# FFN second layer: both halves of the split w2 held in one tile and streamed by one 512-column matmul, with the second half of the bank added on the Vector engine

A Trainium2 kernel in raw Bass, reviewed for correctness before it was run.

## The reference

~~~python
import numpy as np
import jax
import jax.numpy as jnp
def _softmax(x, axis=-1):
    return jax.nn.softmax(x, axis=axis)
def _gelu(x):
    return jax.nn.gelu(x, approximate=True)
def _silu(x):
    return jax.nn.silu(x)
def _sigmoid(x):
    return jax.nn.sigmoid(x)
def _layernorm(x, axis=-1, eps=1e-05):
    m = jnp.mean(x, axis=axis, keepdims=True)
    v = jnp.var(x, axis=axis, keepdims=True)
    return (x - m) / jnp.sqrt(v + eps)
def _scatter_add(tgt, idx, src, axis=0):
    return tgt.at[idx].add(src)
def _segment_sum(src, seg, n):
    return jax.ops.segment_sum(src, seg, n)
kernel_name = 'mk_flamingo_gated_d1_seqx_r4_f8da83'
def setup_inputs(seed: int=0):
    np.random.seed(seed)
    _w = jnp.asarray
    def _rec_inputs():
        import jax
        import jax.numpy as jnp
        _rk = jax.random.key(seed)
        x = 7.22e-05 + 1 * jax.random.normal(jax.random.fold_in(_rk, 1), (64, 128, 256), jnp.float32)
        _lenS = 128 - jax.random.randint(jax.random.fold_in(_rk, 7), (64,), 0, max(1, 128 // 4) + 1, jnp.int32)
        _lenS2 = 128 - jax.random.randint(jax.random.fold_in(_rk, 8), (64,), 0, max(1, 128 // 4) + 1, jnp.int32)
        _ctx_1024P = jax.random.normal(jax.random.fold_in(_rk, 11), (64, 16, 256), jnp.float32)
        _ctx_1024c = jax.random.dirichlet(jax.random.fold_in(_rk, 511), 0.3 * jnp.ones((16,), jnp.float32), (64, 128))
        _ctx_1024t = jnp.einsum('bsk,bkd->bsd', _ctx_1024c, _ctx_1024P)
        _ctx_1024t = _ctx_1024t * jax.lax.rsqrt(jnp.mean(jnp.square(_ctx_1024t)) + 1e-12) * 0.953939
        ctx_1024 = 4.13588e-05 + 0.999923 * (_ctx_1024t + 0.3 * jax.random.normal(jax.random.fold_in(_rk, 611), (64, 128, 256), jnp.float32))
        _g = jax.random.normal(jax.random.fold_in(_rk, 9001), (2, 1), jnp.float32)
        _g = jnp.sign(_g) * jnp.maximum(jnp.abs(_g), 1.0) + (_g == 0) * 1.0
        g_xattn = _g[0]
        g_ffn = _g[1]
        return (x, ctx_1024, g_xattn, g_ffn)
    x, ctx_1024, g_xattn, g_ffn = _rec_inputs()
    def _L0_xattn_setup():
        import jax, jax.numpy as jnp
        import numpy as np
        NUM_HEADS = 16
        key = jax.random.key(seed)
        kq, kk, kv = jax.random.split(key, 3)
        B, S, E = (4, 512, 256)
        Q = jax.random.normal(kq, (B, S, E), dtype=jnp.float32)
        K = jax.random.normal(kk, (B, S, E), dtype=jnp.float32)
        V = jax.random.normal(kv, (B, S, E), dtype=jnp.float32)
        return {'Q': Q, 'K': K, 'V': V}
    _L0_xattn_all = _L0_xattn_setup()
    _L0_xattn_in = {k: v for k, v in _L0_xattn_all.items() if k in ()}
    del _L0_xattn_all
    def _L0_ffn_setup():
        import jax, jax.numpy as jnp
        import numpy as np
        N_BLOCKS = 16
        BLOCK = 64
        TOP_K = N_BLOCKS // 4
        key = jax.random.key(seed)
        ks = jax.random.split(key, 7)
        D, H = (256, 1024)
        s = lambda k, shape, scale: jax.random.normal(k, shape, dtype=jnp.float32) * scale
        return {'x': s(ks[0], (4, 1024, D), 1.0), 'w_router': s(ks[1], (D, N_BLOCKS), 0.03), 'b_router': s(ks[2], (N_BLOCKS,), 0.01), 'w1': s(ks[3], (H, D), 0.03), 'b1': s(ks[4], (H,), 0.01), 'w2': s(ks[5], (D, H), 0.03), 'b2': s(ks[6], (D,), 0.01)}
    _L0_ffn_all = _L0_ffn_setup()
    _L0_ffn_in = {k: v for k, v in _L0_ffn_all.items() if k in ('w_router', 'b_router', 'w1', 'b1', 'w2', 'b2')}
    del _L0_ffn_all
    return {'x': x, 'ctx_1024': ctx_1024, 'g_xattn': g_xattn, 'g_ffn': g_ffn, 'L0_ffn_w_router': _L0_ffn_in['w_router'], 'L0_ffn_b_router': _L0_ffn_in['b_router'], 'L0_ffn_w1': _L0_ffn_in['w1'], 'L0_ffn_b1': _L0_ffn_in['b1'], 'L0_ffn_w2': _L0_ffn_in['w2'], 'L0_ffn_b2': _L0_ffn_in['b2']}
def reference(x, ctx_1024, g_xattn, g_ffn, L0_ffn_w_router, L0_ffn_b_router, L0_ffn_w1, L0_ffn_b1, L0_ffn_w2, L0_ffn_b2):
    import jax
    import jax.numpy as jnp
    def _L0_xattn_ref(Q, K, V):
        import jax, jax.numpy as jnp
        import numpy as np
        NUM_HEADS = 16
        B, S, E = Q.shape
        H = NUM_HEADS
        d_k = E // H
        q = Q.reshape(B, S, H, d_k).transpose(0, 2, 1, 3)
        k = K.reshape(B, S, H, d_k).transpose(0, 2, 1, 3)
        v = V.reshape(B, S, H, d_k).transpose(0, 2, 1, 3)
        scale = 1.0 / np.sqrt(d_k).astype(np.float32)
        scores = jnp.einsum('bhqd,bhkd->bhqk', q, k) * scale
        causal_mask = jnp.tril(jnp.ones((S, S), dtype=bool))
        scores = jnp.where(causal_mask, scores, jnp.finfo(scores.dtype).min)
        attn = jax.nn.softmax(scores, axis=-1)
        out = jnp.einsum('bhqk,bhkd->bhqd', attn, v)
        return out.transpose(0, 2, 1, 3).reshape(B, S, E)
    def _L0_ffn_ref(x, w_router, b_router, w1, b1, w2, b2):
        import jax, jax.numpy as jnp
        import numpy as np
        N_BLOCKS = 16
        BLOCK = 64
        TOP_K = N_BLOCKS // 4
        orig_shape = x.shape
        D = orig_shape[-1]
        xf = x.reshape(-1, D)
        prob = jax.nn.softmax(xf @ w_router + b_router, axis=-1)
        _, idx = jax.lax.top_k(prob, TOP_K)
        mask = (idx[:, :, None] == jnp.arange(N_BLOCKS)[None, None, :]).any(axis=1)
        mask = mask.astype(x.dtype)
        w1b = w1.reshape(N_BLOCKS, BLOCK, D)
        b1b = b1.reshape(N_BLOCKS, BLOCK)
        w2b = jnp.transpose(w2.reshape(D, N_BLOCKS, BLOCK), (1, 2, 0))
        h = jax.nn.relu(jnp.einsum('nd,ebd->neb', xf, w1b) + b1b[None])
        y = jnp.einsum('neb,ebd,ne->nd', h, w2b, mask)
        y = y + b2[None, :]
        return y.reshape(orig_shape)
    x = x + jnp.tanh(g_xattn[0]) * _L0_xattn_ref(_layernorm(x, axis=-1), ctx_1024, ctx_1024)
    x = x + jnp.tanh(g_ffn[0]) * _L0_ffn_ref(_layernorm(x, axis=-1), L0_ffn_w_router, L0_ffn_b_router, L0_ffn_w1, L0_ffn_b1, L0_ffn_w2, L0_ffn_b2)
    return x
_drawn_inputs = setup_inputs
def setup_inputs(seed=0):
    import zlib
    import numpy as np
    out = dict(_drawn_inputs(seed))
    spreads = {}
    factors = {'L0_ffn_b_router': 3.368, 'L0_ffn_b1': 22.703, 'L0_ffn_b2': 7.084}
    for name, (base, spread) in spreads.items():
        noise = np.random.default_rng([zlib.crc32(name.encode()), seed]).standard_normal(out[name].shape)
        drawn = base * np.exp(spread * noise) if base else spread * noise
        out[name] = jnp.asarray(drawn.astype(out[name].dtype))
    for name, factor in factors.items():
        out[name] = (out[name] * factor).astype(out[name].dtype)
    return out
~~~

## The kernel before

This version passed the check below.

Parts that the change does not touch are left out, as marked.

~~~python
from contextlib import ExitStack
import numpy as np
import concourse.bass as bass
from concourse import mybir
ALU = mybir.AluOpType
ACT = mybir.ActivationFunctionType
F32 = mybir.dt.float32
F32R = mybir.dt.float32r
BF16 = mybir.dt.bfloat16
U16 = mybir.dt.uint16
AX_X = mybir.AxisListType.X
P = 128
HEADS = 16
BANKS, BANK = 8, 512
PAIR = 2
PAD = 32
BLOCKS, TOP_K = 16, 4
LN_EPS = 1e-5
NEG = -(2.0 ** 122)
EXP_LOW = -87.33
TAKEN = -(2.0 ** 100)
FILLER = 1.0e30
MAX_LAG = 2
KEYS_BY_PE = 7
ONE_HIGH = 0x3F80
X_AHEAD, C_AHEAD = 8, 4
FFN_LAG = 5
WARM = 16
OUT_LAG = 7
def build(nc, A_x, A_ctx, A_g_xattn, A_g_ffn, A_w_router, A_b_router, A_w1T, A_b1, A_w2T, A_b2, out):
    N, S, D = A_x.shape
    HID = A_w1T.shape[1]
    HD = D // HEADS
    BLOCK = HID // BLOCKS
    KC = D // P
    HC = HID // P
    PAIRS = N // PAIR
    PIECES, PC = HC // 2, 2
    TOKS = PAIR * S
    UNITS = BLOCK // HC
    U = P // PAD
    HB = HEADS // U
    MAX_COL, LEVEL_COL, LEVELS = HD, HD + 1, U - 1
    RIDE_COL = LEVEL_COL + LEVELS
    SCALE = float(HD) ** -0.5
    HALF = S // 2
    WIDTH = HALF + S
    assert S == P and N % PAIR == 0 and HB * S == BANK and HC == 8 and BLOCKS * UNITS == P and RIDE_COL < PAD
    ctx = ExitStack()
    with ctx:
        def sb(name, shape, dt):
            return ctx.enter_context(nc.sbuf_tensor(name, shape, dt))
        def sem(name):
            return ctx.enter_context(nc.semaphore(name))
        score_banks = ctx.enter_context(nc.psum_tensor("score_banks", [P, U, BANK], F32))
        banks = [None] * U + [ctx.enter_context(nc.psum_tensor(f"bank{i}", [P, BANK], F32)) for i in range(U, BANKS)]
        ident = sb("ident", [P, P], F32)
        ident16 = sb("ident16", [P, P], BF16)
        triangle = sb("triangle", [P, P], BF16)
        place = sb("place", [P, U * (P + PAD)], BF16)
        tri = sb("tri", [P, HB, PAD], BF16)
        half_power = sb("half_power", [P, 2], F32)
        minus_one = sb("minus_one", [P, 1], F32)
        scratch = sb("scratch", [P, 1], F32)
        gates = sb("gates", [P, 2], F32)
        tanh_g = sb("tanh_g", [P, 2], F32)
        b2_all = sb("b2_all", [P, D], F32)
        gated_b2 = sb("gated_b2", [P, D], F32)
        br_rows = sb("br_rows", [P, 1], F32)
        adding = sb("adding", [P, PAIR, PAD], F32)
        w_router = sb("w_router", [P, KC, PAD], F32)
        w1_high = sb("w1_high", [P, KC, HC, P], F32R)
        w1_low = sb("w1_low", [P, KC, HC, P], F32R)
        w2_high = sb("w2_high", [P, HC, D], F32R)
        w2_low = sb("w2_low", [P, HC, D], F32R)
        b1_cols = sb("b1_cols", [P, HC], F32)
        w1_stage = sb("w1_stage", [P, KC, BLOCKS, HC, UNITS], F32)
        XS, CS, QS, VS, TS, GS = 12, 4, 2, 5, 3, 8
        x_in = sb("x_in", [P, XS, D], F32)
        c_in = sb("c_in", [P, CS, D], F32)
        stats1 = sb("stats1", [P, 2, 6], F32)
        mv = sb("mv", [P, 2, 2, 2], F32)
        ve = sb("ve", [P, 2, 2], F32)
        rstd = sb("rstd", [P, 2, 2], F32)
        q_pad = sb("q_pad", [P, QS, HEADS, PAD], F32)
        v_pad = sb("v_pad", [P, VS, HEADS, PAD], F32)
        qT = sb("qT", [P, TS, BANK], F32)
        kT = sb("kT", [P, TS, BANK], F32)
        q_parts = sb("q_parts", [P, 2, 2, HEADS, PAD], U16)
        qT_parts = sb("qT_parts", [P, 2, 2, BANK], U16)
        k_parts = sb("k_parts", [P, 2, 2, HEADS, PAD], U16)
        kT_parts = sb("kT_parts", [P, 2, 2, BANK], U16)
        weights = sb("weights", [P, 2, HEADS, S], F32)
        oT = sb("oT", [P, 2, BANK], F32)
        gain = sb("gain", [P, 2, HEADS], F32)
        att = sb("att", [P, D], F32)
        x2 = sb("x2", [P, 2, D], F32)
        stats2 = sb("stats2", [P, 2, 6], F32)
        xn = sb("xn", [P, 2, D], F32)
        x2_b2 = sb("x2_b2", [P, GS, D], F32)
        xT = sb("xT", [P, KC, PAIR, S], F32)
        xT_high = sb("xT_high", [P, 2, KC, PAIR, S], F32R)
        xT_low = sb("xT_low", [P, 2, KC, PAIR, S], F32R)
        xn_parts = sb("xn_parts", [P, 2, 2, D], U16)
        xT_parts = sb("xT_parts", [P, 2, 2, KC, S], U16)
        logitT = sb("logitT", [P, S], F32)
        logit_top = sb("logit_top", [P, PAIR, 8], F32)
        clipped = sb("clipped", [P, PAIR, BLOCKS], F32)
        found = sb("found", [P, PAIR, 8 - TOP_K + 8], F32)
        marked = sb("marked", [P, PAIR, BLOCKS], F32)
        used = sb("used", [P, PAIR, BLOCKS, UNITS], BF16)
        used_all = sb("used_all", [P, 2, TOKS], BF16)
        hid = sb("hid", [P, 4, PC, TOKS], F32)
        w2_stage = hid[:].rearrange("p s c n -> p (s c n)").rearrange("p (c n) -> p c n", c=HC)
        h_high = sb("h_high", [P, 2, HC, TOKS], F32R)
        h_low = sb("h_low", [P, 2, HC, TOKS], F32R)
        y_out = sb("y_out", [P, 2, 2, D], F32)
        x_first_landed, c_first_landed = sem("x_first_landed"), sem("c_first_landed")
        x_landed = [sem(f"x_landed{i}") for i in range(XS // PAIR)]
        c_landed = [sem(f"c_landed{i}") for i in range(CS // PAIR)]
        gates_landed, small_landed = sem("gates_landed"), sem("small_landed")
        b1_landed, br_landed = sem("b1_landed"), sem("br_landed")
        w_landed, W_LOADS = [sem(f"w_landed{i}") for i in range(2)], (1, HC)
        max_landed = [sem(f"max_landed{i}") for i in range(TS)]
        q_spread = [sem(f"q_spread{i}") for i in range(2)]
        x_spread = [sem(f"x_spread{i}") for i in range(2)]
        k_spread = [sem(f"k_spread{i}") for i in range(2)]
        y_stored = [sem(f"y_stored{i}") for i in range(2)]
        q_turned, k_turned, scored, rescored = (sem(n) for n in ("q_turned", "k_turned", "scored", "rescored"))
        attended, att_turned, x_turned = sem("attended"), sem("att_turned"), sem("x_turned")
        routed, route_turned, used_turned = sem("routed"), sem("route_turned"), sem("used_turned")
        hidden_made, ffn_made = sem("hidden_made"), sem("ffn_made")
        q_copied, k_copied, exp_done = sem("q_copied"), sem("k_copied"), sem("exp_done")
        att_copied, x_copied, xT_high_made = sem("att_copied"), sem("x_copied"), sem("xT_high_made")
        hid_clipped, w_high_made = sem("hid_clipped"), sem("w_high_made")
        route_copied, used_made, tanh_done = (sem(n) for n in ("route_copied", "used_made", "tanh_done"))
        tri_made = sem("tri_made")
        numbers_set, filler_set = sem("numbers_set"), sem("filler_set")
        q_zeroed, q_levels_set, place_zeroed, place_made = (sem(n) for n in (
            "q_zeroed", "q_levels_set", "place_zeroed", "place_made"))
        x_stats, x_mean, qn_made = sem("x_stats"), sem("x_mean"), sem("qn_made")
        max_found, router_zeroed = sem("max_found"), sem("router_zeroed")
        recip_done, att_made, x2_made = (sem(n) for n in ("recip_done", "att_made", "x2_made"))
        x2_stats, x2_mean, xn_made = sem("x2_stats"), sem("x2_mean"), sem("xn_made")
        ve_made = sem("ve_made")
        xT_low_made, hid_made, y_made = (sem(n) for n in ("xT_low_made", "hid_made", "y_made"))
        top_found, clipped_made, clipped_found, marked_made = (sem(n) for n in (
            "top_found", "clipped_made", "clipped_found", "marked_made"))
        w_low_also_made = sem("w_low_also_made")
        gated_b2_made, adding_made = sem("gated_b2_made"), sem("adding_made")
        ident16_zeroed, ident16_made, ident_zeroed, ident_made = (sem(n) for n in (
            "ident16_zeroed", "ident16_made", "ident_zeroed", "ident_made"))
        triangle_zeroed, triangle_made = sem("triangle_zeroed"), sem("triangle_made")
        v_zeroed, v_ones_set, v_levels_set = sem("v_zeroed"), sem("v_ones_set"), sem("v_levels_set")
        rstd_made = sem("rstd_made")
        v_made, weighted, x2_b2_made = (sem(n) for n in ("v_made", "weighted", "x2_b2_made"))
        parts_zeroed, parts_ones_set, parts_levels_set, k_parts_made = (sem(n) for n in (
            "parts_zeroed", "parts_ones_set", "parts_levels_set", "k_parts_made"))
        x_parts_made = sem("x_parts_made")
        q_parts_zeroed, q_parts_made = sem("q_parts_zeroed"), sem("q_parts_made")
        w_low_made, h_low_made = sem("w_low_made"), sem("h_low_made")
        HID_BANK, OUT_BANK, M0, M1 = 4, 5, 6, 7
        QUERIES_BY_PE = OUT_LAG + 2
        TURNS_BY_PE = 6
        def q_early(b):
            return b < QUERIES_BY_PE
        def k_early(b):
            return b < KEYS_BY_PE
        TAIL_TILE, TAIL_PIECE = N - OUT_LAG + 2, 2 * (N - FFN_LAG + 1)
        assert TAIL_TILE % 2 == 1 and TAIL_PIECE % 2 == 0
        def out_bank(b):
            return score_banks[:, 0] if b >= TAIL_TILE and b % 2 == 1 else banks[OUT_BANK][:]
        def hid_bank(n):
            return score_banks[:, 1] if n >= TAIL_PIECE and n % 2 == 1 else banks[HID_BANK][:]
        def landed(b):
            return b // PAIR
        def hidden_pair(i):
            p, half = divmod(i - FFN_LAG, 2)
            return (p, 2 * half) if 0 <= p < PAIRS else (None, None)
        def out_tile(i):
            return i - OUT_LAG if 0 <= i - OUT_LAG < N else None
        def router_pair(i):
            b = i - 3
            return b // PAIR if 0 <= b < N and b % PAIR == PAIR - 1 else None
        def used_pair(i):
            return router_pair(i - 1)
        FIRST, LAST = -5, N - 1 + OUT_LAG + 1
        def root_of_x(b):
            return b - 4 - FIRST
        def root_of_x2(b):
            return b + 2 - FIRST
        def x_by_pe(b):
            return b < TURNS_BY_PE or b >= N - 2
        ITERATIONS = range(FIRST, LAST + 1)
        def w_piece(n):
            turn = n % 4
            if n < 4:
                k, e = turn // 2, slice(turn % 2 * BLOCKS // 2, (turn % 2 + 1) * BLOCKS // 2)
                high, low = (t[:, k].rearrange("p c (e r) -> p e c r", e=BLOCKS)[:, e] for t in (w1_high, w1_low))
                return 0, w1_stage[:, k, e], high, low
            c = slice(turn * 2, turn * 2 + 2)
            return 1, w2_stage[:, c], w2_high[:, c], w2_low[:, c]
        def pieces_of(i):
            return {0: (0, 1), 1: (2, 3), 2: (4, 5), 3: (6,), 4: (7,)}.get(i, ())
        W_LOW_BY_POOL = (0, 2, 4)
        block = ctx.enter_context(nc.Block())
        @block.tensor
        def _(pe):
            def q_transposed(b):
                pe.wait_ge(qn_made, b + 1)
                if b >= MAX_LAG:
                    pe.wait_ge(max_found, b - MAX_LAG + 1)
                if b >= 1:
                    pe.wait_ge(q_copied, b)
                for r in range(HB):
                    turned = pe.transpose(banks[OUT_BANK][:, r * S:(r + 1) * S],
                                          q_pad[:, b % QS, r * U:(r + 1) * U].rearrange("p h d -> p (h d)"), ident[:])
                turned.then_inc(q_turned, 1)
            def k_transposed(b):
                pe.wait_ge(v_made, b + 1)
                if b >= 1:
                    pe.wait_ge(k_copied, b)
                for r in range(HB):
                    turned = pe.transpose(banks[HID_BANK][:, r * S:(r + 1) * S],
                                          v_pad[:, b % VS, r * U:(r + 1) * U].rearrange("p h d -> p (h d)"), ident[:])
                turned.then_inc(k_turned, 1)
            def scores(b):
                s = b % TS
                pe.wait_ge(q_copied, b + 1)
                pe.wait_ge(k_copied, b + 1)
                if b == 1:
                    pe.wait_ge(max_found, 1)
                if b >= 2:
                    pe.wait_ge(exp_done, 2 * (b - 1))
                for t in range(2):
                    for late in (1, 0):
                        for u in range(U):
                            rows = slice(u * PAD, (u + 1) * PAD)
                            for half in range(2):
                                first = (2 * half + t) * S
                                place_of = slice(half * HALF, (half + 1) * HALF)
                                start = t * WIDTH + late * HALF
                                pe.matmul(out=score_banks[place_of, u, start:start + (1 + late) * HALF],
                                          lhsT=qT[rows, s, first + late * HALF:first + (1 + late) * HALF],
                                          rhs=kT[rows, s, first:first + (1 + late) * HALF],
                                          start=t == 0 and late == 1, stop=False, tile_position=(u * PAD, half * HALF))
                if b == 0:
                    pe.wait_ge(place_made, U)
                    pe.wait_ge(tri_made, U)
                for j in range(2):
                    for u in range(U):
                        rows = slice(u * PAD, (u + 1) * PAD)
                        for half in range(2):
                            per_head = score_banks[half * HALF:(half + 1) * HALF, u, 0:2 * WIDTH].rearrange(
                                "p (t g k) -> p t g k", t=2, k=HALF)
                            masked = pe.matmul(out=per_head[:, :, 0:3:2, j * PAD:(j + 1) * PAD],
                                               lhsT=place[rows, j * P:j * P + HALF],
                                               rhs=tri[rows].rearrange("p (t g) k -> p t g k", g=2),
                                               start=False, stop=j == 1, tile_position=(u * PAD, half * HALF))
                masked.then_inc(scored, 1)
            def shifted_scores(b):
# ... lines 262 to 267 left out
                for r in range(HB):
                    cols = slice(r * S, (r + 1) * S)
                    for u in range(U):
                        rows = slice(u * PAD, (u + 1) * PAD)
                        made = pe.matmul(out=score_banks[:, u, cols], lhsT=kT[rows, s, cols], rhs=qT[rows, s, cols],
                                         start=True, stop=True, tile_position=(u * PAD, 0))
                made.then_inc(rescored, 1)
            def attention_out(b):
                if b >= 2 and x_by_pe(b - 2):
# ... lines 277 to 279 left out
                for u in range(U):
                    if u % 2 == 0:
                        pe.wait_ge(weighted, 2 * b + u // 2 + 1)
                    for r in range(HB):
                        made = pe.matmul(out=banks[M0][PAD * r:PAD * (r + 1), u * S:(u + 1) * S],
                                         lhsT=v_pad[:, b % VS, r * U + u], rhs=weights[:, b % 2, u * HB + r, :],
                                         start=True, stop=True, tile_position=(0, PAD * r))
                made.then_inc(attended, 1)
            def out_transposed(b):
                s = b % 2
# ... lines 290 to 308 left out
            def router_logits(p, i):
# ... lines 310 to 313 left out
                for t in range(PAIR):
                    for c in range(KC):
                        rows = slice((t * KC + c) * PAD, (t * KC + c + 1) * PAD)
                        made = pe.matmul(out=banks[M1][rows, 0:S], lhsT=w_router[:, c, :], rhs=xT[:, c, t, :],
                                         start=True, stop=True, tile_position=(0, rows.start))
                made.then_inc(routed, 1)
            def logits_transposed(p):
                if p == 0:
                    pe.wait_ge(adding_made, 1)
                pe.wait_ge(route_copied, p + 1)
                pe.matmul(out=banks[M1][:, 0:PAIR * PAD], lhsT=logitT[:], rhs=adding[:].rearrange("p t e -> p (t e)"),
                          start=True, stop=True).then_inc(route_turned, 1)
            def hidden(p, m):
                ps = p % 2
                if m == 0:
                    pe.wait_ge(xT_low_made, p * PAIR + PAIR)
                if m == 0 and p == 0:
                    pe.wait_ge(k_copied, FFN_LAG + 2)
                    pe.wait_ge(w_low_made, 2)
                    pe.wait_ge(w_low_also_made, 2)
                n = PIECES * p + m
                if n > TAIL_PIECE:
                    pe.wait_ge(exp_done, 2 * N)
                    pe.wait_ge(hid_made, PC * (n - 1))
                elif n > 0:
                    pe.wait_ge(hid_made, PC * n)
                for j in range(PC):
                    c = PC * m + j
                    bank = hid_bank(n)[:, j * TOKS:(j + 1) * TOKS]
                    for k in range(KC):
                        high, low = (t[:, ps, k].rearrange("p t s -> p (t s)") for t in (xT_high, xT_low))
                        pe.matmul(out=bank, lhsT=w1_high[:, k, c], rhs=high, start=k == 0, stop=False)
                        pe.matmul(out=bank, lhsT=w1_high[:, k, c], rhs=low, start=False, stop=False)
                        made = pe.matmul(out=bank, lhsT=w1_low[:, k, c], rhs=high, start=False, stop=k == KC - 1)
                made.then_inc(hidden_made, 1)
            def ffn_out(b, half):
                p, t = divmod(b, PAIR)
                bank = out_bank(b)
                toks = slice(t * S, (t + 1) * S)
                if half == 0 and b >= TAIL_TILE:
                    pe.wait_ge(exp_done, 2 * N)
                    pe.wait_ge(y_made, b - 1)
                elif half == 0 and b >= 1:
                    pe.wait_ge(y_made, b)
                if half == 0 and b == 0:
                    pe.wait_ge(q_copied, QUERIES_BY_PE)
                    pe.wait_ge(w_low_made, 3)
                    pe.wait_ge(w_low_also_made, 5)
                if t == 0:
                    pe.wait_ge(h_low_made, PIECES * p + 2 * half + 2)
                for c in range(half * HC // 2, (half + 1) * HC // 2):
                    a, z = c == 0, c == HC - 1
                    high, low = h_high[:, p % 2, c, toks], h_low[:, p % 2, c, toks]
                    pe.matmul(out=bank[:, 0:D], lhsT=high, rhs=w2_high[:, c, :], start=a, stop=False)
                    pe.matmul(out=bank[:, 0:D], lhsT=high, rhs=w2_low[:, c, :], start=False, stop=False)
                    made = pe.matmul(out=bank[:, 0:D], lhsT=low, rhs=w2_high[:, c, :], start=False, stop=z)
                if half == 1:
                    made.then_inc(ffn_made, 1)
            pe.wait_ge(ident_made, 1)
            for n in range(WARM):
                pe.transpose(banks[M0][:, 0:P], ident[:], ident[:])
            for i in ITERATIONS:
                pr, pu = router_pair(i), used_pair(i)
                p, m = hidden_pair(i)
                out_b = out_tile(i)
                if i < 0:
                    if i + 1 == 0:
                        scores(0)
                    if i + 2 >= 0:
                        k_transposed(i + 2)
                        q_transposed(i + 2)
                else:
                    if q_early(i + 2):
                        q_transposed(i + 2)
                    if i > 0 and k_early(i + 2):
                        k_transposed(i + 2)
                    if i + 1 < N:
                        scores(i + 1)
                    if i == 0:
                        k_transposed(i + 2)
                if p is not None:
                    hidden(p, m)
                if out_b is not None:
                    ffn_out(out_b, 0)
                if 0 <= i - 1 < N:
                    attention_out(i - 1)
                if pr is not None:
                    router_logits(pr, i)
                if 0 <= i < N:
                    shifted_scores(i)
                last = i >= N
                if last and p is not None:
                    hidden(p, m + 1)
                if 0 <= i - 2 < N and x_by_pe(i - 2):
                    x_transposed(i - 2)
                if pr is not None:
                    logits_transposed(pr)
                if not last and p is not None:
                    hidden(p, m + 1)
                if out_b is not None:
                    ffn_out(out_b, 1)
                if 0 <= i - 1 < N:
                    out_transposed(i - 1)
        @block.scalar
        def _(act):
# ... lines 419 to 451 left out
            def x_joined(b):
                p, t = divmod(b, PAIR)
                n, slot = divmod(b - TURNS_BY_PE, 2)
                act.wait_ge(x_spread[slot], 16 * (n + 1))
                act.wait_ge(xT_low_made, b - 1)
                act.wait_ge(routed, p)
                act.copy(xT[:, :, t, :].bitcast(U16).rearrange("p c (s h) -> p h c s", h=2),
# ... lines 459 to 463 left out
            def hidden_parts(p, m):
                n = PIECES * p + m
                chunks = slice(PC * m, PC * (m + 1))
                act.wait_ge(hid_made, HC * p + PC * (m + 1))
                act.activation(h_high[:, p % 2, chunks], hid[:, n % 4], ACT.Relu)
                act.activation(hid[:, n % 4], hid[:, n % 4], ACT.Relu).then_inc(hid_clipped, 1)
# ... lines 470 to 477 left out
            def weights_high(i):
                for n in pieces_of(i):
                    w, stage, high, _low = w_piece(n)
                    act.wait_ge(w_landed[w], 16 * W_LOADS[w])
                    act.copy(high, stage).then_inc(w_high_made, 1)
            act.dma_start(c_in[:, 0, :], A_ctx[0]).then_inc(c_first_landed, 16)
            act.dma_start(c_in[:, 1:PAIR, :], A_ctx[1:PAIR].rearrange("b p d -> p b d")).then_inc(c_landed[0], 16)
# ... lines 485 to 500 left out
            for i in ITERATIONS:
# ... lines 502 to 535 left out
                if i == -1:
                    act.wait_ge(gates_landed, 32)
                    act.activation(tanh_g[:], gates[:], ACT.Tanh).then_inc(tanh_done, 1)
        @block.vector
        def _(dve):
# ... lines 541 to 547 left out
                dve.bn_aggr(mv[:, b % 2, kind, :], stats[:, b % 2, :]).then_inc(mean_made, 1)
            def layernorm_stats(b):
                n, slot = divmod(landed(b), XS // PAIR)
                if b == 0:
                    dve.wait_ge(x_first_landed, 16)
                else:
                    dve.wait_ge(x_landed[slot], 16 * (n + 1))
                stats_of(x_in[:, b % XS, :], stats1, 0, b, x_stats, x_mean)
            def normalised(b):
                s = b % 2
                dve.wait_ge(rstd_made, root_of_x(b))
                if QUERIES_BY_PE <= b - QS:
                    dve.wait_ge(q_parts_made, b - QS - QUERIES_BY_PE + 1)
                elif b >= QS:
                    dve.wait_ge(q_turned, b - QS + 1)
                dve.tensor_scalar(q_pad[:, b % QS, :, 0:HD], x_in[:, b % XS, :].rearrange("p (h d) -> p h d", d=HD),
                                  mv[:, s, 0, 0:1], rstd[:, s, 0:1], ALU.subtract, ALU.mult).then_inc(qn_made, 1)
            def row_maximum(b):
                dve.wait_ge(scored, b + 1)
                carrier = b + MAX_LAG
                if carrier >= N:
                    dve.wait_ge(q_parts_made, carrier - QS - QUERIES_BY_PE + 1)
                ride = q_pad[:, carrier % QS, :, RIDE_COL].rearrange("p (t g u) -> p u t g", g=2, u=U)
                found_in = score_banks[:, :, 0:2 * WIDTH].rearrange("p u (t k) -> p u t k", k=WIDTH)
                dve.tensor_reduce(out=ride[:, :, :, 1], in_=found_in[:, :, :, HALF:WIDTH],
                                  axis=AX_X, op=ALU.max, negate=True)
                dve.tensor_reduce(out=ride[:, :, :, 0], in_=found_in[:, :, :, 0:HALF],
                                  axis=AX_X, op=ALU.max, negate=True).then_inc(max_found, 1)
            def attention_added(b):
                s = b % 2
                dve.wait_ge(att_turned, b + 1)
                bank = banks[M1][:].rearrange("p (u r d) -> p u r d", u=U, d=PAD)
                gains = gain[:, s].rearrange("p (u r) -> p u r", u=U)
                dve.reciprocal(gains.unsqueeze(3), bank[:, :, :, HD:HD + 1]).then_inc(recip_done, 1)
                dve.wait_ge(recip_done, b + 1)
                dve.tensor_tensor(att[:].rearrange("p (r u d) -> p u r d", u=U, d=HD), bank[:, :, :, 0:HD],
                                  gains.unsqueeze(3).to_broadcast([P, U, HB, HD]), ALU.mult).then_inc(att_made, 1)
                dve.wait_ge(att_made, b + 1)
                if b == 0:
                    dve.wait_ge(tanh_done, 1)
                dve.scalar_tensor_tensor(x2[:, s], att[:], tanh_g[:, 0:1], x_in[:, b % XS, :],
                                         ALU.mult, ALU.add).then_inc(x2_made, 1)
                dve.wait_ge(x2_made, b + 1)
                stats_of(x2[:, s], stats2, 1, b, x2_stats, x2_mean)
            def normalised_again(b):
                s = b % 2
                dve.wait_ge(rstd_made, root_of_x2(b))
                if b >= 2 and not x_by_pe(b - 2):
                    dve.wait_ge(x_parts_made, b - 2 - TURNS_BY_PE + 1)
                dve.tensor_scalar(xn[:, s], x2[:, s], mv[:, s, 1, 0:1], rstd[:, s, 1:2],
                                  ALU.subtract, ALU.mult).then_inc(xn_made, 1)
            def x_parts(b):
                p, t = divmod(b, PAIR)
                dve.wait_ge(xT_high_made, b + 1)
                dve.tensor_tensor(xT_low[:, p % 2, :, t, :], xT[:, :, t, :],
                                  xT_high[:, p % 2, :, t, :].bitcast(F32), ALU.subtract).then_inc(xT_low_made, 1)
            def finished(b):
                pair = b // PAIR
                dve.wait_ge(ffn_made, b + 1)
                if b % PAIR == 0 and pair >= 2:
                    dve.wait_ge(y_stored[pair % 2], 16 * (pair // 2))
                dve.wait_ge(x2_b2_made, b + 1)
                dve.scalar_tensor_tensor(y_out[:, pair % 2, b % PAIR, :], out_bank(b)[:, 0:D], tanh_g[:, 1:2],
                                         x2_b2[:, b % GS, :], ALU.mult, ALU.add).then_inc(y_made, 1)
            def weights_low(i):
                for n in (n for n in pieces_of(i) if n not in W_LOW_BY_POOL):
                    _w, stage, high, low = w_piece(n)
                    dve.wait_ge(w_high_made, n + 1)
                    dve.tensor_tensor(low, stage, high.bitcast(F32), ALU.subtract).then_inc(w_low_also_made, 1)
            def hidden_masked(p, m):
                n = PIECES * p + m
                dve.wait_ge(hidden_made, n + 1)
                if n == 0:
                    dve.wait_ge(b1_landed, 16 * HC)
                    dve.wait_ge(w_low_made, 3)
                    dve.wait_ge(w_low_also_made, 5)
                if m == 0:
                    dve.wait_ge(used_turned, 16 * (p + 1))
                if n >= 4:
                    dve.wait_ge(h_low_made, n - 3)
                for j in range(PC):
                    c = PC * m + j
                    dve.scalar_tensor_tensor(hid[:, n % 4, j], hid_bank(n)[:, j * TOKS:(j + 1) * TOKS],
                                             b1_cols[:, c:c + 1], used_all[:, p % 2], ALU.add, ALU.mult
                                             ).then_inc(hid_made, 1)
            def route(p):
                bank = banks[M1][:, 0:PAIR * PAD].rearrange("p (t e) -> p t e", e=PAD)
                dve.wait_ge(route_turned, p + 1)
                for t in range(PAIR):
                    dve.max(logit_top[:, t], bank[:, t, 0:BLOCKS]).then_inc(top_found, 1)
                for t in range(PAIR):
                    dve.wait_ge(top_found, PAIR * p + t + 1)
                    dve.tensor_scalar(clipped[:, t], bank[:, t, 0:BLOCKS], logit_top[:, t, 0:1], EXP_LOW,
                                      ALU.subtract, ALU.max).then_inc(clipped_made, 1)
                for t in range(PAIR):
# ... lines 643 to 663 left out
            for i in ITERATIONS:
# ... lines 665 to 698 left out
                if i == FIRST + 2:
                    dve.wait_ge(ident_made, 1)
                    halves = ident[:].rearrange("p (t c e) -> p t c e", c=KC, e=PAD)
                    dve.tensor_tensor(adding[:], halves[:, :, 0], halves[:, :, 1], ALU.add).then_inc(adding_made, 1)
                if i == 0:
                    dve.wait_ge(small_landed, 16 * (KC + 1))
                    dve.wait_ge(tanh_done, 1)
                    dve.tensor_scalar(gated_b2[:], b2_all[:], tanh_g[:, 1:2], None, ALU.mult).then_inc(gated_b2_made, 1)
        @block.gpsimd
        def _(pool):
            def roots(i):
# ... lines 710 to 715 left out
                kinds = slice(0 if from_x else 1, 2 if from_x2 else 1)
                pool.tensor_scalar(ve[:, s, kinds], mv[:, s, kinds, 1], LN_EPS, None, ALU.add).then_inc(ve_made, 1)
                pool.wait_ge(ve_made, i - FIRST)
                pool.tensor_tensor(rstd[:, s, kinds], ve[:, s, kinds], half_power[:, kinds], ALU.pow).then_inc(rstd_made, 1)
# ... lines 720 to 763 left out
            def weights_low(i):
                for n in (n for n in pieces_of(i) if n in W_LOW_BY_POOL):
                    _w, stage, high, low = w_piece(n)
                    pool.wait_ge(w_high_made, n + 1)
                    pool.tensor_tensor(low, stage, high.bitcast(F32), ALU.subtract).then_inc(w_low_made, 1)
            pool.memset(ident[:], 0.0).then_inc(ident_zeroed, 1)
            pool.wait_ge(ident_zeroed, 1)
# ... lines 771 to 787 left out
            for i in ITERATIONS:
# ... lines 789 to 794 left out
                if 0 <= i - 2 < N:
                    b = i - 2
                    if b == 0:
                        pool.wait_ge(gated_b2_made, 1)
                    pool.tensor_tensor(x2_b2[:, b % GS, :], x2[:, b % 2], gated_b2[:], ALU.add).then_inc(x2_b2_made, 1)
                last_p, last_m = hidden_pair(i - 1)
                if last_p is not None:
# ... lines 802 to 828 left out
        def _(sync):
# ... lines 830 to 879 left out
            def used_spread(p):
                if p >= 2:
                    sync.wait_ge(hid_made, HC * (p - 1))
                sync.wait_ge(used_made, p + 1)
                sync.dma_start_transpose(used_all[:, p % 2].rearrange("p (t s) -> p t s", t=PAIR),
# ... lines 885 to 892 left out
            def store(b):
                n, t = divmod(b, PAIR)
                if b < N - PAIR and t == PAIR - 1:
                    sync.wait_ge(y_made, b + 1)
                    sync.dma_start(out[b - 1:b + 1].rearrange("b p d -> p b d"), y_out[:, n % 2]).then_inc(y_stored[n % 2], 16)
                elif b >= N - PAIR:
                    sync.wait_ge(y_made, b + 1)
                    sync.dma_start(out[b], y_out[:, n % 2, t]).then_inc(y_stored[n % 2], 16)
            for i in ITERATIONS:
# ... lines 902 to 917 left out
                if KEYS_BY_PE <= i + 3 < N:
                    keys_spread(i + 3)
                if 0 <= i < HC // 4:
                    for c in range(4 * i, 4 * i + 4):
                        sync.dma_start(w2_stage[:, c], A_w2T.rearrange("(e c r) n -> e c r n", c=HC, r=UNITS)[:, c]
                                       ).then_inc(w_landed[1], 16)
                if HC // 4 <= i < HC // 2:
                    for c in range(4 * i - HC, 4 * i - HC + 4):
                        sync.dma_start(b1_cols[:, c:c + 1], A_b1.rearrange("(e c r) -> e c r", c=HC, r=UNITS)[:, c].unsqueeze(2),
                                       allow_slow_non_contiguous=True).then_inc(b1_landed, 16)
            for n, stored in enumerate(y_stored):
                last = PAIR - 1 if (PAIRS - 1) % 2 == n else 0
                sync.wait_ge(stored, 16 * (len(range(n, PAIRS, 2)) + last))
_INS = [("x", "x"), ("ctx", "ctx_1024"), ("g_xattn", "g_xattn"), ("g_ffn", "g_ffn"),
        ("w_router", "L0_ffn_w_router"), ("b_router", "L0_ffn_b_router"), ("w1T", "L0_ffn_w1"),
        ("b1", "L0_ffn_b1"), ("w2T", "L0_ffn_w2"), ("b2", "L0_ffn_b2")]
def kernel(**inputs):
    import concourse.bacc as bacc
    from concourse.bass_utils import run_bass_kernel_spmd
    nc = bacc.Bacc("TRN2", target_bir_lowering=False, num_devices=1)
    arrays, args = {}, []
    for name, key in _INS:
# ... lines 940 to 942 left out
        args.append(nc.dram_tensor(f"in_{name}", a.shape, mybir.dt.from_np(a.dtype), kind="ExternalInput").ap())
    out = nc.dram_tensor("out_y", arrays["in_x"].shape, F32, kind="ExternalOutput").ap()
    build(nc, *args, out)
    r = run_bass_kernel_spmd(nc, [arrays], core_ids=[0])
    return r.results[0]["out_y"]
~~~

## The change

The high and low parts of w2 move into one tile, `w2_parts`, so that one 512-column matmul per chunk replaces the two 256-column matmuls that shared the stationary operand `high`. Columns 0:D of the output bank collect high×w2_high plus low×w2_high, and columns D:2D collect high×w2_low. The Vector engine adds the second half, times the gate, into `x2_b2`, and `finished` then adds the first half. This saves one stationary load and one matmul per chunk on the Tensor engine.

~~~diff
--- before.py
+++ after.py
@@ -70,10 +70,9 @@
         adding = sb("adding", [P, PAIR, PAD], F32)
         w_router = sb("w_router", [P, KC, PAD], F32)
         w1_high = sb("w1_high", [P, KC, HC, P], F32R)
         w1_low = sb("w1_low", [P, KC, HC, P], F32R)
-        w2_high = sb("w2_high", [P, HC, D], F32R)
-        w2_low = sb("w2_low", [P, HC, D], F32R)
+        w2_parts = sb("w2_parts", [P, HC, 2, D], F32R)
         b1_cols = sb("b1_cols", [P, HC], F32)
         w1_stage = sb("w1_stage", [P, KC, BLOCKS, HC, UNITS], F32)
         XS, CS, QS, VS, TS, GS = 12, 4, 2, 5, 3, 8
         x_in = sb("x_in", [P, XS, D], F32)
@@ -142,9 +141,10 @@
         max_found, router_zeroed = sem("max_found"), sem("router_zeroed")
         recip_done, att_made, x2_made = (sem(n) for n in ("recip_done", "att_made", "x2_made"))
         x2_stats, x2_mean, xn_made = sem("x2_stats"), sem("x2_mean"), sem("xn_made")
         ve_made = sem("ve_made")
-        xT_low_made, hid_made, y_made = (sem(n) for n in ("xT_low_made", "hid_made", "y_made"))
+        xT_low_made, hid_made, y_made, y_half_made = (sem(n) for n in (
+            "xT_low_made", "hid_made", "y_made", "y_half_made"))
         top_found, clipped_made, clipped_found, marked_made = (sem(n) for n in (
             "top_found", "clipped_made", "clipped_found", "marked_made"))
         w_low_also_made = sem("w_low_also_made")
         gated_b2_made, adding_made = sem("gated_b2_made"), sem("adding_made")
@@ -198,9 +198,9 @@
                 k, e = turn // 2, slice(turn % 2 * BLOCKS // 2, (turn % 2 + 1) * BLOCKS // 2)
                 high, low = (t[:, k].rearrange("p c (e r) -> p e c r", e=BLOCKS)[:, e] for t in (w1_high, w1_low))
                 return 0, w1_stage[:, k, e], high, low
             c = slice(turn * 2, turn * 2 + 2)
-            return 1, w2_stage[:, c], w2_high[:, c], w2_low[:, c]
+            return 1, w2_stage[:, c], w2_parts[:, c, 0], w2_parts[:, c, 1]
         def pieces_of(i):
             return {0: (0, 1), 1: (2, 3), 2: (4, 5), 3: (6,), 4: (7,)}.get(i, ())
         W_LOW_BY_POOL = (0, 2, 4)
         block = ctx.enter_context(nc.Block())
@@ -363,11 +363,11 @@
                     pe.wait_ge(h_low_made, PIECES * p + 2 * half + 2)
                 for c in range(half * HC // 2, (half + 1) * HC // 2):
                     a, z = c == 0, c == HC - 1
                     high, low = h_high[:, p % 2, c, toks], h_low[:, p % 2, c, toks]
-                    pe.matmul(out=bank[:, 0:D], lhsT=high, rhs=w2_high[:, c, :], start=a, stop=False)
-                    pe.matmul(out=bank[:, 0:D], lhsT=high, rhs=w2_low[:, c, :], start=False, stop=False)
-                    made = pe.matmul(out=bank[:, 0:D], lhsT=low, rhs=w2_high[:, c, :], start=False, stop=z)
+                    pe.matmul(out=bank[:, 0:2 * D], lhsT=high, rhs=w2_parts[:, c].rearrange("p l n -> p (l n)"),
+                              start=a, stop=False)
+                    made = pe.matmul(out=bank[:, 0:D], lhsT=low, rhs=w2_parts[:, c, 0], start=False, stop=z)
                 if half == 1:
                     made.then_inc(ffn_made, 1)
             pe.wait_ge(ident_made, 1)
             for n in range(WARM):
@@ -591,8 +591,11 @@
                 stats_of(x2[:, s], stats2, 1, b, x2_stats, x2_mean)
             def normalised_again(b):
                 s = b % 2
                 dve.wait_ge(rstd_made, root_of_x2(b))
+                dve.scalar_tensor_tensor(x2_b2[:, b % GS, :], out_bank(b)[:, D:2 * D], tanh_g[:, 1:2],
+                                         x2_b2[:, b % GS, :], ALU.mult, ALU.add).then_inc(y_half_made, 1)
+                dve.wait_ge(y_half_made, b + 1)
                 if b >= 2 and not x_by_pe(b - 2):
                     dve.wait_ge(x_parts_made, b - 2 - TURNS_BY_PE + 1)
                 dve.tensor_scalar(xn[:, s], x2[:, s], mv[:, s, 1, 0:1], rstd[:, s, 1:2],
                                   ALU.subtract, ALU.mult).then_inc(xn_made, 1)
~~~

## The check

The check is the build for the chip, then a run in the instruction-level simulator with its race detector on. The run must end, and the outputs must be finite and agree with the reference within bounds. The ways it can end:

A. it passes
B. a data race: two accesses to the same memory (SBUF, PSUM or DRAM) that nothing orders, a PSUM bank conflict among them
C. a semaphore race: a wait that different increments can meet, or an increment or clear that is not ordered with a wait and can change what the wait sees
D. deadlock or hang: instructions wait on each other for ever, whether the build finds the cycle, the simulator stops, or the run times out
E. NaN or inf turns up in an output or on the way
F. wrong values: finite, but they differ from the reference by more than the check allows
G. a read of memory that was never written or still holds another tile's data, or an access out of bounds
H. the build refuses the kernel: no space, an operand or instruction that the hardware rules do not allow, or a check of the builder such as low-precision accumulation
I. the chip stops the program with an error

## The review, before the run

**Least trusted place: the new instruction in `normalised_again(b)`.** It reads `out_bank(b)[:, D:2 * D]` and reads and writes `x2_b2[:, b % GS, :]`. The only wait in front of it is `dve.wait_ge(rstd_made, root_of_x2(b))`. Waits for `ffn_made` and `x2_b2_made` exist only in `finished(b)`, which runs much later.

**Order against Pool on `x2_b2`.**
- `root_of_x2(b)` is b + 2 − FIRST, which Pool reaches with `roots(i)` in its iteration i = b + 2.
- `pool.tensor_tensor(x2_b2[:, b % GS, :], ...)` runs in that same iteration and carries the later increment `x2_b2_made`. It reads `x2` and `gated_b2`, and no wait ahead of it asks for this Vector instruction.
- Once `rstd_made` arrives, the Vector read-modify-write and the Pool write of the same 256 columns are both free to run. Nothing orders them in either direction.
- `y_half_made` is waited for only by the Vector engine, so it does not hold Pool back.
- At b = 0, slot 0 has never been written unless Pool happens to win. A Vector read that goes first meets the NaN fill.
- For b ≥ 8 the slot holds tile b − 8, and Pool may overwrite the addition.

**Order against TensorE on the bank.**
- `ffn_out(b, ...)` runs in iteration b + OUT_LAG = b + 7. The new read runs around b + 2, because the Vector engine calls `normalised_again(i - 2)` in its iteration i. The product it wants does not exist yet.
- For b = 0 to 4, bank 5 still carries transposed queries: `q_early` holds for tiles 0 to 8, and each fills all 512 columns. ScalarE drains that bank under `q_copied`, which this read does not observe.
- From b = 5 (iteration 7), the bank belongs to `ffn_out(b - 5, ...)`. That matmul group waits for `y_made` (from `ffn_out(1, ...)` on), not for this read, and the read does not wait for `ffn_made`. A Vector read can therefore meet TensorE writes in one bank and quadrant. The Trainium skill's PSUM page says such accesses must be guarded by bank and quadrant and otherwise raise a collision.
- For odd b ≥ 59 the same call reads `score_banks[:, 0]`, which for b = 59 and 61 is still used for scores at iteration b + 2.

**Numerics if it ran on.** Tiles 0 to 4 would gain gated query values, unless Pool overwrote them. Every tile would lose its own high×w2_low term. Values would be wrong too, but the unordered accesses come first.

**Checked and safe.**
- `w2_parts` is P×HC×2×D, the same bytes as the two old tiles, and `w_piece` hands out matching [P, 2, D] views. The ScalarE copy and the subtractions keep their semaphores.
- The rearranged `rhs` is contiguous: 512 columns, one full bank. The Trainium skill's TensorE page allows 512 moving columns for every dtype.
- `start=a` on the first 512-column matmul clears and writes the whole bank. Later matmuls accumulate in both halves, and `low` accumulates into 0:D only. `stop` falls on the last matmul, as before.
- `ffn_out` still waits for `w_low_made` 3 and `w_low_also_made` 5, and `h_low_made` is unchanged.
- The new Vector instruction has one PSUM tensor input and an SBUF output, with matching [P, 256] shapes. `tanh_g` is complete by iteration 2, because DVE waited for `tanh_done`.
- `y_half_made` gets one increment per tile and its wait is b + 1, so nothing hangs.

**Which failure shows first.** At b = 0 the Vector/Pool conflict on `x2_b2[:, 0]` is already there, and the bank conflicts come on top. The rival outcome is a read of the unwritten slot, if the Vector read is judged before Pool's write begins.

The addition belongs in `finished(b)`, after its waits for `ffn_made` and `x2_b2_made`.

Chances: A 2%, B 63%, C 2%, D 2%, E 13%, F 8%, G 8%, H 1%, I 1%.

Forecast: B

## The result

The version failed with a data race.

~~~text
PsumBankConflict: PSUM bank conflict (core 0): DVE READ(bank5) and the earlier Activation READ(bank5) both use PSUM bank 5, partitions 0-31, and nothing orders them: the earlier instruction is Activation instruction #28 and engine DVE is only synchronized with Activation instructions through #27. Two engines may not access one 2048-byte PSUM bank within the same 32-partition quadrant at the same time, reads included and whether or not their bytes overlap (here partitions 0-127 on Activation and 0-127 on DVE): the bank is one single-ported RAM per partition and the hardware does not arbitrate. On trn2 the NEFF runs to completion and NRT reports TRAINIUM_NC_ERROR_TYPE_PSUM_COLLISION (NRT_EXEC_COMPLETED_WITH_ERR, code 1004), a colliding read can return corrupted data and a colliding Activation or DVE write is mostly dropped; measured for every pairing of a PE write, an Activation read or write and a DVE read or write in one block, clean across quadrants and across banks. Order the two with a semaphore wait, or put them on different banks. (neuron-cc's scheduler fences such pairs, in a pass concourse does not run; Tile serializes the accesses to each PSUM bank.)
Prior Instruction I-9425 : ACT TensorCopy wait:S[q_turned]>=5 out=[dt.float32@qT_set+512:[[1536, 128], [1, 512]]] in=[dt.float32@bank5_set:[[512, 128], [1, 512]]]  update:S[q_copied]++1
Current Instruction I-11022 : DVE TensorScalarPtr wait:S[rstd_made]>=7 out=[dt.float32@x2_b2_set:[[2048, 128], [1, 256]]] in=[dt.float32@bank5_set+256:[[512, 128], [1, 256]], dt.float32@tanh_g_set+1:[[2, 128], [1, 1]], dt.float32@x2_b2_set:[[2048, 128], [1, 256]]] op0=AluOpType.mult reverse0=False op1=AluOpType.add reverse1=False apply_transpose=False is_tensor_scalar_addr=False is_scalar_tensor_tensor=True is_tensor_tensor_scan=False negate_second_output=False  update:S[y_half_made]++1
~~~

## The repair

A later version passed the same check. Against the failing version:

~~~diff
--- before.py
+++ after.py
@@ -586,36 +586,36 @@
                 if b == 0:
                     dve.wait_ge(tanh_done, 1)
                 dve.scalar_tensor_tensor(x2[:, s], att[:], tanh_g[:, 0:1], x_in[:, b % XS, :],
                                          ALU.mult, ALU.add).then_inc(x2_made, 1)
                 dve.wait_ge(x2_made, b + 1)
                 stats_of(x2[:, s], stats2, 1, b, x2_stats, x2_mean)
             def normalised_again(b):
                 s = b % 2
                 dve.wait_ge(rstd_made, root_of_x2(b))
-                dve.scalar_tensor_tensor(x2_b2[:, b % GS, :], out_bank(b)[:, D:2 * D], tanh_g[:, 1:2],
-                                         x2_b2[:, b % GS, :], ALU.mult, ALU.add).then_inc(y_half_made, 1)
-                dve.wait_ge(y_half_made, b + 1)
                 if b >= 2 and not x_by_pe(b - 2):
                     dve.wait_ge(x_parts_made, b - 2 - TURNS_BY_PE + 1)
                 dve.tensor_scalar(xn[:, s], x2[:, s], mv[:, s, 1, 0:1], rstd[:, s, 1:2],
                                   ALU.subtract, ALU.mult).then_inc(xn_made, 1)
             def x_parts(b):
                 p, t = divmod(b, PAIR)
                 dve.wait_ge(xT_high_made, b + 1)
                 dve.tensor_tensor(xT_low[:, p % 2, :, t, :], xT[:, :, t, :],
                                   xT_high[:, p % 2, :, t, :].bitcast(F32), ALU.subtract).then_inc(xT_low_made, 1)
             def finished(b):
                 pair = b // PAIR
                 dve.wait_ge(ffn_made, b + 1)
                 if b % PAIR == 0 and pair >= 2:
                     dve.wait_ge(y_stored[pair % 2], 16 * (pair // 2))
                 dve.wait_ge(x2_b2_made, b + 1)
+                dve.scalar_tensor_tensor(x2_b2[:, b % GS, :], out_bank(b)[:, D:2 * D], tanh_g[:, 1:2],
+                                         x2_b2[:, b % GS, :], ALU.mult, ALU.add).then_inc(y_half_made, 1)
+                dve.wait_ge(y_half_made, b + 1)
                 dve.scalar_tensor_tensor(y_out[:, pair % 2, b % PAIR, :], out_bank(b)[:, 0:D], tanh_g[:, 1:2],
                                          x2_b2[:, b % GS, :], ALU.mult, ALU.add).then_inc(y_made, 1)
             def weights_low(i):
                 for n in (n for n in pieces_of(i) if n not in W_LOW_BY_POOL):
                     _w, stage, high, low = w_piece(n)
                     dve.wait_ge(w_high_made, n + 1)
                     dve.tensor_tensor(low, stage, high.bitcast(F32), ALU.subtract).then_inc(w_low_also_made, 1)
             def hidden_masked(p, m):
                 n = PIECES * p + m
~~~

## Which parts matter

Each of these was run through the same check:

- only the part of the repair at lines 595 to 597 (from `dve.scalar_tensor_tensor(x2_b2[:, b % GS, :], out_bank(b)[:, D:2 * D],`) of the failing version: passed the check
- only the part of the repair at lines 613 to 613 (from `dve.scalar_tensor_tensor(y_out[:, pair % 2, b % PAIR, :], out_bank(b)[`) of the failing version: failed with a data race, as before

## Why

**The fault.** The change put the addition of the second bank half into `normalised_again(b)`:

`dve.scalar_tensor_tensor(x2_b2[:, b % GS, :], out_bank(b)[:, D:2 * D], tanh_g[:, 1:2],`

The only wait in front of it in that function is `dve.wait_ge(rstd_made, root_of_x2(b))`. That wait says the statistics of `x2` are ready. It says nothing about the output bank.

**Counting out the message.**
- The DVE instruction waits for `rstd_made>=7`. `root_of_x2(b)` is b + 2 − FIRST = b + 7, so this is tile 0, and the output is `x2_b2` slot 0.
- `out_bank(0)` is `banks[OUT_BANK]`, bank 5, and D:2D gives the offset 256 in the message.
- The Activation instruction waits for `q_turned>=5`. `q_transposed` increments `q_turned` once per tile from tile 0, so this copy drains tile 4. Its output `qT_set+512` is slot 4 % TS = 1.
- PE calls `q_transposed(i + 2)`, so tile 4 is turned into bank 5 in PE iteration 2. `q_early` holds for tiles 0 to 8, so bank 5 belongs to the queries until tile 8 has been copied.
- The copy's completion is `q_copied` 5. PE first asks for that in `q_transposed(5)`, in its iteration 3. The DVE read asks for nothing of the kind. The tool says DVE is ordered only through Activation instruction #27, and the copy is #28.

Both accesses are reads, but they use one bank on partitions 0-127 of two engines, and the checker counts reads against reads.

The read is also far too early for its purpose. `ffn_out(0, 0)` and `ffn_out(0, 1)` run in PE iteration OUT_LAG = 7, so bank 5 cannot yet hold the product of tile 0. In the printed code, only `finished(b)` waits for `ffn_made`.

**The repair.** Run alone, removing the three lines from `normalised_again` passes the check. Run alone, adding the three lines to `finished` fails with the same data race, because the early read is still there. So the removal is what ends the race. It is a cure, since the unordered read no longer exists.

The addition in `finished` has no part in ending the race. It restores the arithmetic. With the removal alone, high×w2_low is still computed into columns D:2D and nobody reads it. The check passed without that term, so its bounds are too wide to notice the loss.

In `finished` the addition is ordered at both ends:
- `ffn_made` and `x2_b2_made` stand before it.
- `y_half_made` holds the last instruction until the sum is written.
- `y_made` comes after both bank reads, and `ffn_out` waits for `y_made` before it refills the bank.

**Not settled.** The tool's output as printed holds one report. By the printed code, Pool's write of `x2_b2[:, b % GS, :]` and the early DVE update of the same slot look unordered too. No run reported that pair, and the Pool lines just before it are left out. What the outputs of the failing version would have been is likewise not run.

## On a chip

It would do harm on a chip whenever the two reads overlap: the Trainium skill's PSUM page reports that a ScalarE read and a VectorE read of one bank and quadrant raise the collision error (status 1004) and that colliding readers mostly get wrong data. Even without overlap, the code shows that the read comes before `ffn_out` has made the tile's product, so it would add foreign values to `x2_b2` unless a later Pool write replaced them.

## The review in hindsight

The forecast was right, and the deciding step was to compare the waits in front of the new read with those in `finished(b)`. The review then counted who owns bank 5 at that time and wrote "ScalarE drains that bank under `q_copied`, which this read does not observe". That is the pair of engines and the bank that the tool reported.

Two flaws are real. First, it expected another conflict to show first: "At b = 0 the Vector/Pool conflict on `x2_b2[:, 0]` is already there, and the bank conflicts come on top." The first report was the bank conflict, also at b = 0. Nothing in the review decided which would come first, and it did not name tile 4 as the copy that meets tile 0.

Second, it listed the loss of a term among its grounds for wrong values: "Every tile would lose its own high×w2_low term. Values would be wrong too". The run with the removal alone drops exactly that term for every tile and passes. The size of a low-order correction against the check's bounds was not estimated. Whether the gated query values of tiles 0 to 4 would have failed the check is not run.

## What to carry to other kernels

When a change adds a reader of an accumulator bank, find the producer's completion wait (here `ffn_made`) and check that it stands before the new read in the same engine's code. In a software pipeline, work out the trip in which the producer runs and the trip in which the reader runs, and list what else uses the bank in between. Two reads on different engines conflict in one PSUM bank and quadrant just as a read and a write do. A pass does not show that a correction term is still used: here the version with the removal alone passed with that term never read.
